# A change to a kernel

A Trainium2 kernel in raw Bass. Each change is traced through the code before it is run; then its result is given, and at the end why.

## The inputs

The reference program's inputs, by name, type and shape:

~~~text
x: float32 [8, 128, 512]
ctx_4096: float32 [8, 128, 512]
mask_BxSxS2_bk0: bool [8, 128, 128]
L0_attn_up_w: float32 [128, 512]
L0_attn_gate_w: float32 [128, 512]
L0_attn_local_point: float32 [128]
L0_attn_local_approx_output: float32 [512, 128]
L0_attn_fuse_weight: float32 [512, 128, 6]
L0_attn_discount_factor: float32 [6]
L0_attn_ffn_gate_w: float32 [1248, 512]
L0_attn_ffn_up_w: float32 [1248, 512]
L0_attn_ffn_down_w: float32 [512, 1248]
L0_xattn_position_bias: float32 [32, 128, 128]
L0_xattn_ln_weight: float32 [512]
L0_xattn_w_q: float32 [4096, 512]
L0_xattn_w_k: float32 [4096, 512]
L0_xattn_w_v: float32 [4096, 512]
L0_xattn_w_out: float32 [512, 4096]
L0_ffn_Wg: float32 [1376, 512]
L0_ffn_Wu: float32 [1376, 512]
L0_ffn_Wd: float32 [512, 1376]
L0_ffn_ag: float32 [1376]
L0_ffn_au: float32 [1376]
L0_ffn_ad: float32 [512]
~~~

## The kernel

This version passes the check below. Parts that the changes do not touch are left out, as marked.

~~~python
from contextlib import ExitStack
import concourse.bass as bass
from concourse import mybir
P = 128
F32 = mybir.dt.float32
F32R = mybir.dt.float32r
U8 = mybir.dt.uint8
U32 = mybir.dt.uint32
I32 = mybir.dt.int32
ALU = mybir.AluOpType
ACT = mybir.ActivationFunctionType
AX_X = mybir.AxisListType.X
BATCH, SEQ, D = 8, 128, 512
HALVES = 2
HB = BATCH // HALVES
N = HB * SEQ
C = D // P
TT = N // P
HEADS = 32
GH = 4
GROUPS = HEADS // GH
# ... lines 22 to 25 left out
F1 = -(-1248 // P)
F3 = -(-1376 // P)
LN_EPS = 1e-5
RMS_EPS = 1e-5
MASKED = 1e30
A1, T1 = 1 + F1, POLY + F1
AX0, TX0 = HALVES * A1, HALVES * T1
A30, T30 = AX0 + HALVES * HEADS, TX0 + HALVES * HEADS
POLY_STEPS = 3 + ORDERS
STAGE_V = 4
# ... lines 36 to 41 stand in the diff
COLS = COL_AU + F3
PEEL1, PEEL3 = 3, 4
SCANS = (GROUPS - 2) * GH
SCAN = F3 * 3 * D // SCANS
assert SCAN * SCANS == F3 * 3 * D and SCAN <= 2 * N
LOW_BITS = 0xFFF
LOOP1, LOOP3 = (F1 - 1 - PEEL1) // 2, (F3 - 1 - PEEL3) // 2
def decoder_kernel(nc, xT, ctxT, x_tok, mask, consts, ad, a1, b1, ax, bx, wv, bias, w3, out):
    with ExitStack() as ctx:
        def sb(name, shape, dt=F32):
            return ctx.enter_context(nc.sbuf_tensor(name, shape, dt))
        def two(name, shape, dt=F32):
            return [sb(f"{name}{i}", shape, dt) for i in range(2)]
        def sem(name):
            return ctx.enter_context(nc.semaphore(name))
# ... lines 57 to 60 left out
        feat_hi, feat_lo = two("feat_hi", [P, C, N], F32R), two("feat_lo", [P, C, N], F32R)
        ctx_hi, ctx_lo = two("ctx_hi", [P, C, N], F32R), two("ctx_lo", [P, C, N], F32R)
        tile_hi, tile_lo = two("tile_hi", [P, N], F32R), two("tile_lo", [P, N], F32R)
        gated = sb("gated", [P, N])
        pair0, pair1 = sb("pair0", [P, 2 * N]), sb("pair1", [P, 2 * N])
        hidden = [pair0[:, 0:N], pair0[:, N:]]
        delta, delta_kept = pair1[:, 0:N], pair1[:, N:]
# ... lines 68 to 77 stand in the diff
        mask_u8 = mask_words[:].bitcast(U8)
        mask_add = sb("mask_add", [P, BATCH, P])
        row_valid = sb("row_valid", [P, BATCH])
        row_max, neg_max = sb("row_max", [P, HB]), sb("neg_max", [P, HB])
        row_sum, row_inv = sb("row_sum", [P, HB]), sb("row_inv", [P, HB])
        resid = sb("resid", [P, HALVES * TT, D])
        normed = sb("normed", [P, TT, D])
# ... lines 85 to 88 left out
        scale, rms_scale = sb("scale", [P, TT]), sb("rms_scale", [P, TT])
        neg_mean = sb("neg_mean", [P, TT])
        exponent = sb("exponent", [P, TT])
        ident = sb("ident", [P, P])
        table_in, table_out = sb("table_in", [P, 1]), sb("table_out", [P, 1])
        bank = [ctx.enter_context(nc.psum_tensor(f"bank{i}", [P, 512], F32)) for i in range(4)]
        acc = [ctx.enter_context(nc.psum_tensor(f"acc{t}", [P, D], F32)) for t in range(TT)]
        a_dma, b_dma = [sem("a_dma0"), sem("a_dma1")], [sem("b_dma0"), sem("b_dma1")]
        gate_dma = sem("gate_dma")
        chunk_dma = [sem(f"chunk_dma{c}") for c in range(C)]
        stage_dma = sem("stage_dma")
        bias_dma = [sem("bias_dma0"), sem("bias_dma1")]
        const_dma, mask_dma, resid_dma, out_dma = sem("const_dma"), sem("mask_dma"), sem("resid_dma"), sem("out_dma")
        a_hi_ok, a_lo_ok, b_hi_ok, b_lo_ok = sem("a_hi_ok"), sem("a_lo_ok"), sem("b_hi_ok"), sem("b_lo_ok")
        stage_hi_ok, stage_lo_ok = sem("stage_hi_ok"), sem("stage_lo_ok")
        tile_hi_ok, tile_lo_ok = sem("tile_hi_ok"), sem("tile_lo_ok")
        feat_hi_ok, feat_lo_ok = sem("feat_hi_ok"), sem("feat_lo_ok")
        first_mm = sem("first_mm")
        a_used = sem("a_used")
        b_used = sem("b_used")
        score_mm, prob_t_mm, pv_mm, v_mm = sem("score_mm"), sem("prob_t_mm"), sem("pv_mm"), sem("v_mm")
        feat_mm = sem("feat_mm")
        acc_full = sem("acc_full")
        silu_ok, hidden_ok = sem("silu_ok"), sem("hidden_ok")
        poly_ok, ratio_in, ratio_ok = sem("poly_ok"), sem("ratio_in"), sem("ratio_ok")
        q_ok, k_ok, v_ok = sem("q_ok"), sem("k_ok"), sem("v_ok")
        biased_ok, masked_ok, neg_max_ok, exp_ok = sem("biased_ok"), sem("masked_ok"), sem("neg_max_ok"), sem("exp_ok")
        inv_ok, prob_ok, prob_t_ok = sem("inv_ok"), sem("prob_ok"), sem("prob_t_ok")
# ... lines 117 to 122 stand in the diff
        last_stats = sem("last_stats")
        last_moments, last_scale = sem("last_moments"), sem("last_scale")
        last_sum, last_offset, last_act_ok = sem("last_sum"), sem("last_offset"), sem("last_act_ok")
        last_ok, last_out_dma = sem("last_ok"), sem("last_out_dma")
        table_in_ok = sem("table_in_ok")
        ident_set, ident_ok = sem("ident_set"), sem("ident_ok")
        block = ctx.enter_context(nc.Block())
        def staged(k):
            return C + k
        @block.sync
        def _(sp):
            def load_a(n, par, src):
                if not isinstance(n, int) or n >= 2:
                    sp.wait_ge(a_lo_ok, n)
# ... lines 137 to 141 left out
            def load_bias(g, par, src):
                if not isinstance(g, int) or g >= 2:
                    sp.wait_ge(biased_ok, (g - 1) * GH)
                sp.dma_start(bias_sb[par][:], src).then_inc(bias_dma[par], 16)
            sp.dma_start(a_raw[0][:, 0:C * P], a1[0][:, 0:C * P]).then_inc(gate_dma, 16)
            for c in range(1, C):
                sp.dma_start(stage[:, c * N:(c + 1) * N], xT[0][:, c * N:(c + 1) * N]).then_inc(chunk_dma[c], 16)
            sp.dma_start(a_raw[0][:, C * P:], a1[0][:, C * P:]).then_inc(a_dma[0], 16)
# ... lines 150 to 170 left out
            def load_piece(k, par):
                sp.wait_ge(piece_free, k + 1)
                sp.dma_start(pair0[:, 0:SCAN] if par == 0 else pair1[:, 0:SCAN],
                             pieces[:, bass.ds(k * SCAN, SCAN)]).then_inc(piece_dma[par], 16)
# ... lines 175 to 201 left out
            for t in range(TT - 1):
                sp.wait_ge(last_act_ok, t + 1)
                sp.dma_start(out[1, t], resid[:, TT + t, :]).then_inc(last_out_dma, 16)
            sp.wait_ge(last_ok, 1)
            sp.dma_start(out[1, TT - 1][:P // 2], resid[:P // 2, 2 * TT - 1, :]).then_inc(last_out_dma, 16)
            sp.wait_ge(last_out_dma, (TT + 1) * 16)
        @block.gpsimd
        def _(pool):
            pool.memset(ident[:], 0.0).then_inc(ident_set, 1)
            pool.wait_ge(ident_set, 1)
            pool.memset(exponent[:], -0.5)
            pool.affine_select(out=ident[:], in_=ident[:], compare_op=ALU.not_equal, fill=1.0, base=0,
                               pattern=[[-1, P]], channel_multiplier=1).then_inc(ident_ok, 1)
# ... lines 215 to 217 left out
            def load_stage(k, src):
                pool.wait_ge(stage_lo_ok, k + staged(-1))
# ... lines 220 to 227 left out
            def scales(p):
                pool.wait_ge(moments_ok, p + 1)
                ins = inverse_root(scale[:], variance, LN_EPS)
                if p < 2:
                    for factor in (variance, rms_scale[:]):
# ... lines 233 to 235 left out
                        ins = pool.tensor_tensor(rms_scale[:], factor, scale[:], ALU.mult)
                    ins.then_inc(root_step, 1)
                    roots[0] += 1
                    pool.wait_ge(root_step, roots[0])
                    ins = inverse_root(rms_scale[:], rms_scale[:], RMS_EPS)
                ins.then_inc(scale_ok, 1)
            load_stage(1, xT[1])
# ... lines 243 to 248 stand in the diff
            for h in range(HALVES):
                load_stage(h * GROUPS + (STAGE_V + 1), wv[1])
                scales(1 + h)
                with pool.Fori(1, GROUPS) as i:
                    load_stage(i + (h * GROUPS + STAGE_V + 1), wv[i + 1])
                if h == 0:
                    pool.wait_ge(top_ok, 1)
                    pool.partition_all_reduce(piece_all[:, 1:2], piece_all[:, 0:1], P, bass.bass_isa.ReduceOp.max).then_inc(all_ok, 1)
                    pool.wait_ge(all_ok, 1)
                    pool.tensor_copy(low_flag[:], piece_all[:, 1:2]).then_inc(flag_ok, 1)
            def add_scaled(p, t):
                pool.wait_ge(acc_read, p * TT + t + 1)
                x = resid[:, (p % 2) * TT + t, :]
                pool.tensor_tensor(x, normed[:, t, :], x, ALU.add).then_inc(acc_sum, 1)
# ... lines 263 to 266 left out
            for t in range(TT):
                pool.wait_ge(part_ok, t + 1)
                pool.dma_start(out[0, t], resid[:, t, :]).then_inc(out_dma, 16)
            for t in range(TT - 1):
                add_scaled(5, t)
            for t in range(TT):
                pool.wait_ge(last_moments, t + 1)
                inverse_root(scale[:, t:t + 1], moments[:, t, 1:2], LN_EPS).then_inc(last_scale, 1)
            pool.wait_ge(out_dma, TT * 16)
        @block.tensor
        def _(pe):
            def passes(out_ap, w_hi, w_lo, x_hi, x_lo, start, stop):
                products = [(w_hi, x_hi)] + [(w_hi, x_lo)] * (x_lo is not None) + [(w_lo, x_hi)] * (w_lo is not None)
                for k, (w, x) in enumerate(products):
                    mm = pe.matmul(out_ap, w, x, start=start and k == 0, stop=stop and k == len(products) - 1,
                                   skip_group_check=True)
                return mm
            def project(bank_, par, which, half, x_hi=feat_hi, x_lo=feat_lo, low=True):
                for c in range(C):
                    mm = passes(bank_[:], a_hi[par][:, which, c, :], a_lo[par][:, which, c, :] if low else None,
                                x_hi[half][:, c, :], x_lo[half][:, c, :], c == 0, c == C - 1)
                return mm
            def down(m, par, part, first=False, last=False, low=True):
                pe.wait_ge(b_lo_ok, m + 1)
                pe.wait_ge(tile_lo_ok, m + 1)
                for t in range(TT):
                    if first and part > 0:
                        pe.wait_ge(acc_read, (part - 1) * TT + t + 1)
                    rows = slice(t * P, (t + 1) * P)
                    mm = passes(acc[t][:], tile_hi[par][:, rows], tile_lo[par][:, rows], b_hi[par][:],
                                b_lo[par][:] if low else None,
                                first, last)
                    if last and t < TT - 1:
                        mm.then_inc(acc_full, 1)
                mm.then_inc(b_used, 1)
            def transposes(p, c, bank_, src):
                pe.wait_ge(operand_ok, (p + 1) * TT)
# ... lines 304 to 311 stand in the diff
                mm.then_inc(v_mm, 1)
            def gate(a, par, half, done, low=True):
                pe.wait_ge(a_lo_ok, a + 2)
                pe.wait_ge(silu_ok, done)
                project(bank[0], par, 0, half, low=low).then_inc(first_mm, 1)
            def up(par, half, done, low=True):
                pe.wait_ge(hidden_ok, done)
                project(bank[1], par, 1, half, low=low).then_inc(a_used, 1)
            pe.wait_ge(ident_ok, 1)
            for h in range(HALVES):
                a0, t0, s0 = h * A1, h * T1, h * F1
# ... lines 323 to 326 left out
                if h == 0:
                    pe.wait_ge(a_lo_ok, 1)
                    for c in range(C):
                        pe.wait_ge(stage_lo_ok, c + 1)
                        mm = passes(bank[0][:], a_hi[0][:, 0, c, :], a_lo[0][:, 0, c, :],
                                    feat_hi[0][:, c, :], feat_lo[0][:, c, :], c == 0, c == C - 1)
                    mm.then_inc(first_mm, 1)
                    pe.wait_ge(a_lo_ok, 2)
                else:
                    pe.wait_ge(a_lo_ok, a0 + 2)
                    pe.wait_ge(stage_lo_ok, staged(1))
                    pe.wait_ge(silu_ok, s0)
                    project(bank[0], a0 % 2, 0, h).then_inc(first_mm, 1)
                    pe.wait_ge(hidden_ok, s0)
                project(bank[1], a0 % 2, 1, h).then_inc(a_used, 1)
                if h > 0:
                    down(t0 - 1, (t0 - 1) % 2, h - 1, last=True)
                pe.wait_ge(a_lo_ok, a0 + 3)
                pe.wait_ge(poly_ok, h * POLY_STEPS + 1)
                project(bank[0], (a0 + 1) % 2, 0, h).then_inc(first_mm, 1)
                pe.wait_ge(poly_ok, h * POLY_STEPS + 4)
                pe.wait_ge(tile_lo_ok, t0 + 1)
                project(bank[1], (a0 + 1) % 2, 1, h).then_inc(a_used, 1)
# ... lines 350 to 358 left out
            f, a, h = F1 - 1, 2 * A1 - 1, 1
            transposes(0, 0, bank[2], normed)
            gate(a, a % 2, h, s0 + f)
            transposes(0, 1, bank[3], normed)
            up(a % 2, h, s0 + f)
            pe.wait_ge(feat_lo_ok, 1)
            transposes(0, 2, bank[2], normed)
# ... lines 366 to 451 stand in the diff
                    gate(a, (A30 + h * F3 + sf) % 2, h, done, low=low)
# ... lines 453 to 466 stand in the diff
                gate(A30 + 2, A30 % 2, 0, s0 + 2, low=low)
                down(T30, T30 % 2, 4, first=True, low=low)
                up(A30 % 2, 0, s0 + 2, low=low)
                down(T30 + 1, (T30 + 1) % 2, 4, low=low)
                for f in range(3, PEEL3):
                    step3(f, f, 0)
                with pe.Fori(0, LOOP3) as i:
# ... lines 474 to 480 left out
                pe.wait_ge(feat_lo_ok, 3 * C + 1)
                transposes(3, 2, bank[2], x1)
                pe.wait_ge(feat_lo_ok, 3 * C + 2)
# ... lines 484 to 486 left out
                pe.wait_ge(feat_lo_ok, 4 * C)
# ... lines 488 to 505 left out
        def _(act):
            act.dma_start(stage[:, 0:N], xT[0][:, 0:N]).then_inc(chunk_dma[0], 16)
            act.wait_ge(table_in_ok, 1)
            act.activation(table_out[:], table_in[:], ACT.Exp)
            def split_a(n, par):
                act.wait_ge(a_dma[par], n * 8 + (16 - 8 * par))
                if not isinstance(n, int) or n >= 2:
                    act.wait_ge(a_used, n - 1)
                act.activation(a_hi[par][:].rearrange("p w c k -> p (w c k)"), a_raw[par][:], ACT.Copy).then_inc(a_hi_ok, 1)
            def split_b(m, par):
# ... lines 516 to 518 left out
                act.activation(b_hi[par][:], b_raw[par][:], ACT.Copy).then_inc(b_hi_ok, 1)
            def split_stage(k, hi):
                act.wait_ge(stage_dma, k * 16)
                act.activation(hi[:].rearrange("p c n -> p (c n)"), stage[:], ACT.Copy).then_inc(stage_hi_ok, 1)
            def tile_from(m, par, src):
                if not isinstance(m, int) or m >= 2:
                    act.wait_ge(b_used, m - 1)
                act.activation(tile_hi[par][:], src, ACT.Copy).then_inc(tile_hi_ok, 1)
            def silu(a, done, last_block, f):
                act.wait_ge(first_mm, a + 1)
                act.wait_ge(hidden_ok, done)
                if last_block:
                    act.activation(gated[:], bank[0][:], ACT.Silu, scale=const[:, bass.ds(f + COL_AG, 1)]).then_inc(silu_ok, 1)
                else:
                    act.activation(gated[:], bank[0][:], ACT.Silu).then_inc(silu_ok, 1)
            def feed(a, apar, m, mpar, done, last_block=False, f=0, split_next=True, between=None):
# ... lines 535 to 540 left out
                act.wait_ge(hidden_ok, done + 1)
                tile_from(m, mpar, hidden[mpar])
            def chunk(p, c, bank_):
                act.wait_ge(feat_mm, p * C + c + 1)
                if p < 2:
                    act.activation(feat_hi[p % 2][:, c, :], bank_[:], ACT.Copy,
                                   scale=const[:, COL_LNW + c:COL_LNW + c + 1]).then_inc(feat_hi_ok, 1)
                else:
# ... lines 549 to 555 stand in the diff
            act.wait_ge(gate_dma, 16)
            split_half_a(0)
            for c in range(C):
                act.wait_ge(chunk_dma[c], 16)
                act.activation(feat_hi[0][:, c, :], stage[:, c * N:(c + 1) * N], ACT.Copy).then_inc(stage_hi_ok, 1)
            act.wait_ge(a_dma[0], 16)
            split_half_a(1)
            act.wait_ge(const_dma, 16)
            act.wait_ge(ratio_in, 1)
            act.activation(ratio[:], ratio_log[:], ACT.Exp).then_inc(ratio_ok, 1)
            for h in range(HALVES):
                a0, t0, s0 = h * A1, h * T1, h * F1
# ... lines 568 to 572 left out
                act.wait_ge(a_used, a0 + 1)
# ... lines 574 to 583 left out
                act.wait_ge(hidden_ok, s0 + 1)
# ... lines 585 to 592 left out
            a, m, done = 2 * A1 - 1, TX0 - 1, HALVES * F1 - 1
            chunk(0, 0, bank[2])
            silu(a, done, False, 0)
            chunk(0, 1, bank[3])
            split_a(a + 1, (a + 1) % 2)
            chunk(0, 2, bank[2])
            split_b(m, m % 2)
# ... lines 600 to 605 stand in the diff
                n = g * GH + j
                if behind == 0:
                    split_stage(STAGE_V + 1, wv_hi)
                act.wait_ge(first_mm, n + (AX0 + 1))
                if behind >= 1:
                    act.wait_ge(score_mm, n)
                act.activation(q_sb[:], bank[0][:], ACT.Copy).then_inc(q_ok, 1)
                split_a(n + (AX0 + 1), (AX0 + j + 1) % 2)
# ... lines 614 to 620 stand in the diff
                    tile_from(n + (TX0 - 1), (TX0 + j - 1) % 2, bank[1][:])
                if has_values:
                    copy_values(n + (HB + 1), bank[3], 1 - gpar, j)
                if feature_part is not None:
                    chunk(feature_part, j, bank[2])
                exponentials(n)
                if j == GH - 1 and has_next:
                    act.wait_ge(v_mm, n + (HB + 1))
                    act.wait_ge(stage_dma, g * 16 + 16 * (STAGE_V + 2))
                    act.activation(wv_hi[:].rearrange("p c n -> p (c n)"), stage[:], ACT.Copy).then_inc(stage_hi_ok, 1)
            def copy_probs(n, behind=2):
                act.wait_ge(prob_t_mm, n)
                if behind >= 2:
                    act.wait_ge(pv_mm, n - 1)
                act.activation(prob_t[:], bank[2][:], ACT.Copy).then_inc(prob_t_ok, 1)
            def exponentials(n):
                act.wait_ge(neg_max_ok, n + 1)
# ... lines 638 to 644 stand in the diff
                head(0, j, 0, behind=min(j, 2))
            with act.Fori(0, (GROUPS - 2) // 2) as i:
                for e in (1, 2):
                    for j in range(GH):
                        head(i * 2 + e, j, e % 2)
            for j in range(GH):
                head(GROUPS - 1, j, 1, feature_part=1)
# ... lines 652 to 659 left out
            s0 = HALVES * F1
# ... lines 661 to 667 left out
            act.wait_ge(pv_mm, HN)
            tile_from(T30 - 1, (T30 - 1) % 2, bank[3][:])
            split_b(T30, T30 % 2)
            act.wait_ge(hidden_ok, s0 + 1)
# ... lines 672 to 687 left out
            act.wait_ge(hidden_ok, s0 + f + 1)
# ... lines 689 to 697 left out
            for t in range(TT - 1):
                act.wait_ge(last_offset, t + 1)
                x = resid[:, TT + t, :]
                act.activation(x, x, ACT.Identity, scale=scale[:, t:t + 1], bias=neg_mean[:, t:t + 1]).then_inc(last_act_ok, 1)
# ... lines 702 to 704 left out
        def _(dve):
            def low(out_ap, whole, high):
# ... lines 707 to 782 left out
            def normalise(p, k):
# ... lines 784 to 793 left out
                if p < 2:
                    after_steps()
                    for t in range(TT):
                        dve.tensor_scalar(normed[:, t, :], resid[:, (p % 2) * TT + t, :], rms_scale[:, t:t + 1], None,
                                          ALU.mult).then_inc(operand_ok, 1)
            dve.memset(table_in[:], 0.0).then_inc(table_in_ok, 1)
            def split_half_a(which):
                dve.wait_ge(a_hi_ok, which + 1)
                low(a_lo[0][:, which].rearrange("p c k -> p (c k)"), a_raw[0][:, which * C * P:(which + 1) * C * P],
                    a_hi[0][:, which].rearrange("p c k -> p (c k)").bitcast(F32)).then_inc(a_lo_ok, 1)
            split_half_a(0)
            for c in range(C):
                dve.wait_ge(stage_hi_ok, c + 1)
                low(feat_lo[0][:, c, :], stage[:, c * N:(c + 1) * N], feat_hi[0][:, c, :].bitcast(F32)).then_inc(stage_lo_ok, 1)
# ... lines 808 to 812 left out
            for h in range(HALVES):
                a0, t0, s0, p0 = h * A1, h * T1, h * F1, h * POLY_STEPS
# ... lines 815 to 818 left out
                dve.wait_ge(first_mm, a0 + 1)
                dve.tensor_scalar(delta, bank[0][:], const[:, COL_POINT:COL_POINT + 1], None, ALU.subtract).then_inc(poly_ok, 1)
                dve.wait_ge(poly_ok, p0 + 1)
                dve.tensor_tensor(delta_kept, delta, delta, ALU.mult).then_inc(poly_ok, 1)
                dve.wait_ge(poly_ok, p0 + 2)
                dve.scalar_tensor_tensor(out=delta_kept, in0=delta_kept, scalar=THD ** 2, in1=delta,
                                         op0=ALU.is_le, op1=ALU.mult).then_inc(poly_ok, 1)
                if h == 0:
                    dve.wait_ge(ratio_ok, 1)
                dve.wait_ge(a_used, a0 + 1)
                if h > 0:
                    dve.wait_ge(tile_lo_ok, t0)
                tile_rest(t0, t0 % 2, bank[1][:])
                dve.scalar_tensor_tensor(out=hidden[(t0 + 1) % 2], in0=bank[1][:], scalar=ratio[:, 0:1], in1=delta,
                                         op0=ALU.mult, op1=ALU.mult).then_inc(poly_ok, 1)
# ... lines 834 to 836 left out
                for m in range(1, POLY):
                    if m + 1 < POLY:
                        dve.wait_ge(poly_ok, p0 + 3 + m)
                        dve.wait_ge(tile_lo_ok, t0 + m)
                        dve.scalar_tensor_tensor(out=hidden[(t0 + m + 1) % 2], in0=hidden[(t0 + m) % 2],
                                                 scalar=ratio[:, m:m + 1], in1=(delta if m < KEEP_ORDER else delta_kept),
                                                 op0=ALU.mult, op1=ALU.mult).then_inc(poly_ok, 1)
# ... lines 844 to 847 left out
                product(a0 + 1, s0, t0 + POLY, (t0 + POLY) % 2, False, 0)
                split_b(t0 + POLY, (t0 + POLY) % 2)
                dve.wait_ge(hidden_ok, s0 + 1)
                tile_rest(t0 + POLY, (t0 + POLY) % 2, hidden[(t0 + POLY) % 2])
                if h == 0:
                    step1(1, 1, after=lambda: split_stage(1, feat_hi[1], feat_lo[1]))
                    step1(2, 2, after=lambda: split_stage(2, ctx_hi[0], ctx_lo[0]))
# ... lines 855 to 860 stand in the diff
                    step1(2, 2, before=lambda: normalise(0, 0))
                with dve.Fori(0, LOOP1) as i:
# ... lines 863 to 868 stand in the diff
            chunk(0, 1, bank[3])
            split_a(a + 1, (a + 1) % 2)
            product(a, done, m, m % 2, False, 0)
            chunk(0, 2, bank[2])
            split_b(m, m % 2)
            dve.wait_ge(hidden_ok, done + 1)
            tile_rest(m, m % 2, hidden[m % 2])
            chunk(0, 3, bank[3])
            def head(g, j, gpar, half, behind=2, feature_part=None, has_next=True, past_half=None, before=None):
                n = g * GH + j
                if behind == 0:
                    split_stage(STAGE_V + 1, wv_hi, wv_lo)
                if behind >= 1:
                    divide(n, half if past_half is None else past_half)
                split_a(n + (AX0 + 1), (AX0 + j + 1) % 2)
                if behind >= 1:
                    split_b(n + (TX0 - 1), (TX0 + j - 1) % 2)
                if before is not None:
                    before()
                dve.wait_ge(score_mm, n + 1)
                dve.wait_ge(bias_dma[gpar], g * 8 + (16 - 8 * gpar))
                dve.tensor_tensor(score[:], bank[0][:].rearrange("p (b k) -> p b k", b=HB),
                                  bias_sb[gpar][:, j * SEQ:(j + 1) * SEQ].unsqueeze(1).broadcast_to([P, HB, SEQ]),
                                  ALU.add).then_inc(biased_ok, 1)
                dve.wait_ge(mask_ok, 2)
                dve.wait_ge(biased_ok, n + 1)
                for b in range(HB):
                    ins = dve.tensor_tensor_reduce(score[:, b, :], score[:, b, :], mask_add[:, half * HB + b, :], 1.0, -3e38,
                                                   ALU.add, ALU.max, row_max[:, b:b + 1])
                ins.then_inc(masked_ok, 1)
                dve.wait_ge(masked_ok, n + 1)
                dve.tensor_scalar(neg_max[:], row_max[:], -1.0, None, ALU.mult).then_inc(neg_max_ok, 1)
                if behind >= 1:
                    tile_rest(n + (TX0 - 1), (TX0 + j - 1) % 2, bank[1][:])
                if feature_part is not None:
                    chunk(feature_part, j, bank[2])
                if j == GH - 1 and has_next:
                    split_stage(g + (STAGE_V + 2), wv_hi, wv_lo)
            def look_at(k, par):
                dve.wait_ge(piece_dma[par], k * 8 + (16 - 8 * par))
                dve.tensor_scalar(piece[par], piece[par], LOW_BITS, None, ALU.bitwise_and).then_inc(piece_bits, 1)
                dve.wait_ge(piece_bits, k + 1)
                dve.tensor_reduce(piece_top[:, bass.ds(k, 1)], piece[par], AX_X, ALU.max).then_inc(piece_free, 1)
            def divide(n, half):
                dve.wait_ge(exp_ok, n)
                dve.reciprocal(row_inv[:], row_sum[:]).then_inc(inv_ok, 1)
# ... lines 915 to 921 stand in the diff
            for j in range(GH):
                head(0, j, 0, 0, behind=min(j, 2), before=ends.get(j))
            with dve.Fori(0, (GROUPS - 2) // 2) as i:
                for e in (1, 2):
                    for j in range(GH):
                        head(i * 2 + e, j, e % 2, 0,
                             before=lambda: look_at(i * (2 * GH) + ((e - 1) * GH + j), j % 2))
            dve.wait_ge(piece_free, SCANS + 2)
            dve.tensor_reduce(piece_all[:, 0:1], piece_top[:], AX_X, ALU.max).then_inc(top_ok, 1)
# ... lines 931 to 944 left out
            s0 = HALVES * F1
# ... lines 946 to 954 left out
            dve.wait_ge(hidden_ok, s0 + 1)
# ... lines 956 to 970 left out
            dve.wait_ge(hidden_ok, s0 + f + 1)
# ... lines 972 to 980 left out
            last = TT - 1
            for t in range(TT):
# ... lines 983 to 986 left out
                dve.tensor_tensor(normed[:, t, :], acc[t][:], ad_sb[:], ALU.mult).then_inc(acc_read, 1)
            x = resid[:, TT + last, :]
            dve.wait_ge(acc_read, 6 * TT)
            dve.tensor_tensor(x, normed[:, last, :], x, ALU.add).then_inc(last_sum, 1)
            def measured(t):
# ... lines 992 to 995 left out
                dve.bn_stats(stats[:, t, :], resid[:, TT + t, :]).then_inc(last_stats, 1)
                dve.wait_ge(last_stats, t + 1)
                dve.bn_aggr(moments[:, t, :], stats[:, t, :]).then_inc(last_moments, 1)
            def offset(t):
                dve.wait_ge(last_scale, t + 1)
                dve.scalar_tensor_tensor(out=neg_mean[:, t:t + 1], in0=moments[:, t, 0:1], scalar=-1.0,
                                         in1=scale[:, t:t + 1], op0=ALU.mult, op1=ALU.mult).then_inc(last_offset, 1)
# ... lines 1003 to 1007 left out
            dve.tensor_scalar(x, x, moments[:, last, 0:1], scale[:, last:TT], ALU.subtract, ALU.mult).then_inc(last_ok, 1)
# ... lines 1009 to 1013 left out
def kernel(**inputs):
# ... lines 1015 to 1018 left out
    def feature_major(x):
        return x.reshape(HALVES, N, C, P).transpose(0, 3, 2, 1).reshape(HALVES, P, C * N)
# ... lines 1021 to 1023 left out
    def out_maps(w, tiles):
        w = np.concatenate([w.T, np.zeros((tiles * P - w.shape[1], D), w.dtype)])
        return w.reshape(tiles, P, D)
    def columns(v, tiles):
        v = np.concatenate([v, np.zeros(tiles * P - v.shape[0], v.dtype)])
        return v.reshape(tiles, P).T
    def pair(w0, w1, tiles):
        return np.concatenate([in_maps(w0, tiles), in_maps(w1, tiles)], axis=2)
# ... lines 1032 to 1038 stand in the diff
            columns(g["L0_attn_local_point"], 1), columns(g["L0_xattn_ln_weight"], C),
            np.broadcast_to(g["L0_attn_discount_factor"], (P, ORDERS)),
            columns(g["L0_ffn_ag"], F3), columns(g["L0_ffn_au"], F3)], axis=1),
        "ad": np.broadcast_to(g["L0_ffn_ad"], (P, D)),
        "a1": np.concatenate([pair(g["L0_attn_gate_w"], g["L0_attn_up_w"], 1),
                              pair(g["L0_attn_ffn_gate_w"], g["L0_attn_ffn_up_w"], F1)]),
        "b1": np.concatenate([out_maps(g["L0_attn_local_approx_output"], 1)]
                             + [out_maps(g["L0_attn_fuse_weight"][:, :, m], 1) for m in range(ORDERS)]
# ... lines 1047 to 1058 left out
~~~

## The check

Each version is built for the chip and then run in the instruction-level simulator with its race detector on. The run must end, and the outputs must be finite and agree with the reference within bounds. A version can fail by a data race, a semaphore race, a deadlock, NaN or inf, wrong values, a read of memory that it has not written, or a refusal by the build. The simulator fills memory that was never written with NaN and refuses most reads of bytes that still belong to an earlier tile. The race detector takes semaphore waits and drains, with what follows from them, as order. Queue order serves between TensorE's matmuls and transposes, except in the row-tile case below; on another engine it does not order a compute instruction's write after an earlier compute instruction's read, whatever the distance. It also counts as data races, when nothing orders them, two engines on one PSUM bank and 32-partition quadrant, reads included; two matmuls from different row tiles of one tiling mode into one bank and quadrant; and two Pool instructions in which different Q7 cores both read or both write the same 16 partitions, the cores being counted from each operand's start partition. A wait on an engine's compute instruction covers its earlier compute instructions. Most reads of SBUF or PSUM bytes last written under another tensor's name are refused, padding included.

## Change 1, to the kernel above

~~~diff
--- before.py
+++ after.py
@@ -36,6 +36,7 @@
 LAST_A, LAST_T = A30 + HALVES * F3 - 1, T30 + HALVES * F3 - 1
 HN = HALVES * HEADS
 PART_END = [T1 - 1, TX0 - 1, TX0 + HEADS - 1, T30 - 1, T30 + F3 - 1, LAST_T]
+FEW = P // HB
 COL_POINT, COL_LNW, COL_DISC = 0, 1, 1 + C
 COL_AG = COL_DISC + ORDERS
 COL_AU = COL_AG + F3
@@ -68,10 +69,12 @@
         piece = [pair0[:, 0:SCAN].bitcast(I32), pair1[:, 0:SCAN].bitcast(I32)]
         piece_top, piece_all = sb("piece_top", [P, SCANS]), sb("piece_all", [P, 2])
         low_flag = sb("low_flag", [P, 1], I32)
+        value_rows = sb("value_rows", [P, HB])
+        many, keys_flag = sb("many", [P, BATCH + 2]), sb("keys_flag", [P, 1], I32)
         ratio_log, ratio = sb("ratio_log", [P, ORDERS]), sb("ratio", [P, ORDERS])
         q_sb, k_sb = sb("q_sb", [P, N]), sb("k_sb", [P, N])
         v_sb = two("v_sb", [P, HB, GH * P])
-        score, prob = sb("score", [P, HB, P]), sb("prob", [P, HB, P])
+        score, prob = sb("score", [P, HB, P]), sb("prob", [P, N])
         prob_t = sb("prob_t", [P, HB * P])
         bias_sb = two("bias_sb", [P, GH * P])
         mask_words = sb("mask_words", [P, BATCH, SEQ // 4], U32)
@@ -117,6 +120,8 @@
         mask_ok = sem("mask_ok")
         acc_read, acc_sum, moments_ok, scale_ok = sem("acc_read"), sem("acc_sum"), sem("moments_ok"), sem("scale_ok")
         ln_step, operand_ok, part_ok = sem("ln_step"), sem("operand_ok"), sem("part_ok")
+        rows_in, value_rows_ok = sem("rows_in"), sem("value_rows_ok")
+        many_ok, keys_flag_ok = sem("many_ok"), sem("keys_flag_ok")
         piece_dma = [sem("piece_dma0"), sem("piece_dma1")]
         piece_free, piece_bits, top_ok, all_ok, flag_ok = sem("piece_free"), sem("piece_bits"), sem("top_ok"), sem("all_ok"), sem("flag_ok")
         root_step = sem("root_step")
@@ -243,6 +248,11 @@
             for h in range(HALVES):
                 pool.dma_start(resid[:, h * TT:(h + 1) * TT, :], x_tok[h]).then_inc(resid_dma, 16)
             load_stage(2, ctxT[0])
+            pool.wait_ge(many_ok, 2)
+            pool.partition_all_reduce(many[:, BATCH + 1:BATCH + 2], many[:, BATCH:BATCH + 1], P,
+                                      bass.bass_isa.ReduceOp.max).then_inc(many_ok, 1)
+            pool.wait_ge(many_ok, 3)
+            pool.tensor_copy(keys_flag[:], many[:, BATCH + 1:BATCH + 2]).then_inc(keys_flag_ok, 1)
             load_stage(3, ctxT[1])
             load_stage(STAGE_V, wv[0])
             scales(0)
@@ -304,8 +314,8 @@
                 for t in range(TT):
                     mm = pe.transpose(bank_[:, t * P:(t + 1) * P], src[:, t, c * P:(c + 1) * P], ident[:])
                 mm.then_inc(feat_mm, 1)
-            def values(bank_, b, half):
-                cols = slice(b * P, (b + 1) * P)
+            def values(bank_, b, half, few):
+                cols = slice(N - P, N) if few else slice(b, N, HB)
                 for c in range(C):
                     mm = passes(bank_[:], ctx_hi[half][:, c, cols], ctx_lo[half][:, c, cols],
                                 wv_hi[:, c, :], wv_lo[:, c, :], c == 0, c == C - 1)
@@ -366,86 +376,111 @@
             down(TX0 - 2, (TX0 - 2) % 2, h)
             pe.wait_ge(feat_lo_ok, 2)
             transposes(0, 3, bank[3], normed)
-            pe.wait_ge(stage_lo_ok, staged(STAGE_V))
-            for b in range(HB):
-                pe.wait_ge(feat_lo_ok, C - 1 + b % 2)
-                if b >= 2:
-                    pe.wait_ge(v_ok, b - 1)
-                values(bank[2 + b % 2], b, 0)
-            def head(g, j, gpar, half, next_half, behind=2, feature_part=None, features_done=0,
-                     part=2, out_first=False, out_last=False):
-                n, apar = g * GH + j, (AX0 + j) % 2
-                pe.wait_ge(a_lo_ok, n + (AX0 + 2))
-                if behind >= 1:
-                    pe.wait_ge(biased_ok, n)
-                else:
-                    pe.wait_ge(silu_ok, HALVES * F1)
-                project(bank[0], apar, 0, half).then_inc(first_mm, 1)
-                if behind >= 2:
-                    pe.wait_ge(tile_lo_ok, n + (TX0 - 1))
-                elif behind == 1:
-                    pe.wait_ge(k_ok, n)
-                else:
-                    pe.wait_ge(hidden_ok, HALVES * F1)
-                project(bank[1], apar, 1, half, ctx_hi, ctx_lo).then_inc(a_used, 1)
-                if behind == 0:
-                    down(TX0 - 1, (TX0 - 1) % 2, 1, last=True)
-                if behind >= 1:
-                    if features_done:
-                        pe.wait_ge(feat_lo_ok, features_done)
-                    turn_probs(n, bank[2], behind)
-                if next_half is not None:
-                    pe.wait_ge(stage_lo_ok, g + staged(STAGE_V + 1))
-                    pe.wait_ge(v_ok, n + HB)
-                    values(bank[3], j, next_half)
-                pe.wait_ge(q_ok, n + 1)
-                pe.wait_ge(k_ok, n + 1)
+            def attention(few):
+                pe.wait_ge(stage_lo_ok, staged(STAGE_V))
                 for b in range(HB):
-                    cols = slice(b * SEQ, (b + 1) * SEQ)
-                    mm = pe.matmul(bank[0][:, cols], q_sb[:, cols], k_sb[:, cols], start=True, stop=True)
-                mm.then_inc(score_mm, 1)
-                if behind >= 1:
-                    weigh_values(n, j, gpar, bank[1])
-                if feature_part is not None:
-                    transposes(feature_part, j, bank[2], normed if feature_part < 2 else resid[:, 0:TT, :])
-                if behind >= 2:
-                    down(n + (TX0 - 2), (TX0 + j) % 2, part, first=out_first, last=out_last)
-            def turn_probs(n, bank_, behind=2):
-                pe.wait_ge(prob_ok, n)
-                if behind >= 2:
-                    pe.wait_ge(prob_t_ok, n - 1)
-                else:
-                    pe.wait_ge(v_ok, HB)
-                for b in range(HB):
-                    mm = pe.transpose(bank_[:, b * SEQ:(b + 1) * SEQ], prob[:, b, :], ident[:])
-                mm.then_inc(prob_t_mm, 1)
-            def weigh_values(n, j, gpar, bank_):
-                pe.wait_ge(prob_t_ok, n)
-                pe.wait_ge(v_ok, n + ((HB - j) if j else 0))
-                vpar, hh = (gpar, j - 1) if j else (1 - gpar, GH - 1)
-                for b in range(HB):
-                    mm = pe.matmul(bank_[:, b * SEQ:(b + 1) * SEQ], v_sb[vpar][:, b, hh * P:(hh + 1) * P],
-                                   prob_t[:, b * SEQ:(b + 1) * SEQ], start=True, stop=True)
-                mm.then_inc(pv_mm, 1)
-            pe.wait_ge(feat_lo_ok, C)
-            for j in range(GH):
-                head(0, j, 0, 0, 0, behind=min(j, 2), out_first=(j == 2))
-            with pe.Fori(0, (GROUPS - 2) // 2) as i:
-                for e in (1, 2):
-                    for j in range(GH):
-                        head(i * 2 + e, j, e % 2, 0, 0)
-            for j in range(GH):
-                head(GROUPS - 1, j, 1, 0, 1, feature_part=1, features_done=C + j)
-            pe.wait_ge(feat_lo_ok, 2 * C)
-            for j in range(GH):
-                head(GROUPS, j, 0, 1, 1, part=2 + (j >= 2), out_first=(j == 2), out_last=(j == 1),
-                     features_done=2 * C if j == 0 else 0)
-            with pe.Fori(0, (GROUPS - 2) // 2) as i:
-                for e in (1, 2):
-                    for j in range(GH):
-                        head(i * 2 + (GROUPS + e), j, e % 2, 1, 1, part=3)
-            for j in range(GH):
-                head(2 * GROUPS - 1, j, 1, 1, None, part=3, feature_part=2, features_done=2 * C + j)
+                    pe.wait_ge(feat_lo_ok, C - 1 + b % 2)
+                    if few and b >= 2:
+                        pe.sem_inc(v_mm, 1)
+                        continue
+                    if b >= 2:
+                        pe.wait_ge(v_ok, b - 1)
+                    values(bank[2 + b % 2], b, 0, few)
+                def head(g, j, gpar, half, next_half, behind=2, feature_part=None, features_done=0,
+                         part=2, out_first=False, out_last=False):
+                    n, apar = g * GH + j, (AX0 + j) % 2
+                    pe.wait_ge(a_lo_ok, n + (AX0 + 2))
+                    if behind >= 1:
+                        pe.wait_ge(biased_ok, n)
+                    else:
+                        pe.wait_ge(silu_ok, HALVES * F1)
+                    project(bank[0], apar, 0, half).then_inc(first_mm, 1)
+                    if behind >= 2:
+                        pe.wait_ge(tile_lo_ok, n + (TX0 - 1))
+                    elif behind == 1:
+                        pe.wait_ge(k_ok, n)
+                    else:
+                        pe.wait_ge(hidden_ok, HALVES * F1)
+                    project(bank[1], apar, 1, half, ctx_hi, ctx_lo).then_inc(a_used, 1)
+                    if behind == 0:
+                        down(TX0 - 1, (TX0 - 1) % 2, 1, last=True)
+                    if behind >= 1:
+                        if features_done:
+                            pe.wait_ge(feat_lo_ok, features_done)
+                        turn_probs(n, bank[2], behind)
+                    if next_half is not None:
+                        pe.wait_ge(stage_lo_ok, g + staged(STAGE_V + 1))
+                        pe.wait_ge(v_ok, n + HB)
+                        if few and j > 0:
+                            pe.sem_inc(v_mm, 1)
+                        else:
+                            values(bank[3], j, next_half, few)
+                    pe.wait_ge(q_ok, n + 1)
+                    pe.wait_ge(k_ok, n + 1)
+                    for b in range(HB):
+                        keys = slice((b + 1) * SEQ - (FEW if few else SEQ), (b + 1) * SEQ)
+                        mm = pe.matmul(bank[0][:, keys], q_sb[:, b * SEQ:(b + 1) * SEQ], k_sb[:, keys], start=True, stop=True)
+                    mm.then_inc(score_mm, 1)
+                    if behind >= 1:
+                        weigh_values(n, j, gpar, bank[1])
+                    if feature_part is not None:
+                        transposes(feature_part, j, bank[2], normed if feature_part < 2 else resid[:, 0:TT, :])
+                    if behind >= 2:
+                        down(n + (TX0 - 2), (TX0 + j) % 2, part, first=out_first, last=out_last)
+                def turn_probs(n, bank_, behind=2):
+                    pe.wait_ge(prob_ok, n)
+                    if behind >= 2:
+                        pe.wait_ge(prob_t_ok, n - 1)
+                    else:
+                        pe.wait_ge(v_ok, HB)
+                    if few:
+                        mm = pe.transpose(bank_[:, 0:P], prob[:, N - P:], ident[:])
+                    else:
+                        for b in range(HB):
+                            mm = pe.transpose(bank_[:, b * SEQ:(b + 1) * SEQ], prob[:, b:N:HB], ident[:])
+                    mm.then_inc(prob_t_mm, 1)
+                def weigh_values(n, j, gpar, bank_):
+                    pe.wait_ge(prob_t_ok, n)
+                    pe.wait_ge(v_ok, n + ((HB - j) if j else 0))
+                    vpar, hh = (gpar, j - 1) if j else (1 - gpar, GH - 1)
+                    for b in range(HB):
+                        turned = prob_t[:, 0:SEQ] if few else prob_t[:, b * SEQ:(b + 1) * SEQ]
+                        mm = pe.matmul(bank_[:, b * SEQ:(b + 1) * SEQ], v_sb[vpar][:, b, hh * P:(hh + 1) * P], turned,
+                                       start=True, stop=True)
+                    mm.then_inc(pv_mm, 1)
+                pe.wait_ge(feat_lo_ok, C)
+                for j in range(GH):
+                    head(0, j, 0, 0, 0, behind=min(j, 2), out_first=(j == 2))
+                with pe.Fori(0, (GROUPS - 2) // 2) as i:
+                    for e in (1, 2):
+                        for j in range(GH):
+                            head(i * 2 + e, j, e % 2, 0, 0)
+                for j in range(GH):
+                    head(GROUPS - 1, j, 1, 0, 1, feature_part=1, features_done=C + j)
+                pe.wait_ge(feat_lo_ok, 2 * C)
+                for j in range(GH):
+                    head(GROUPS, j, 0, 1, 1, part=2 + (j >= 2), out_first=(j == 2), out_last=(j == 1),
+                         features_done=2 * C if j == 0 else 0)
+                with pe.Fori(0, (GROUPS - 2) // 2) as i:
+                    for e in (1, 2):
+                        for j in range(GH):
+                            head(i * 2 + (GROUPS + e), j, e % 2, 1, 1, part=3)
+                for j in range(GH):
+                    head(2 * GROUPS - 1, j, 1, 1, None, part=3, feature_part=2, features_done=2 * C + j)
+                pe.wait_ge(feat_lo_ok, 3 * C)
+                pe.wait_ge(biased_ok, HN)
+                gate(A30, A30 % 2, 0, HALVES * F1)
+                turn_probs(HN, bank[2])
+                pe.wait_ge(tile_lo_ok, T30 - 1)
+                up(A30 % 2, 0, HALVES * F1)
+                weigh_values(HN, 0, 0, bank[3])
+                down(T30 - 2, T30 % 2, 3)
+            pe.wait_ge(keys_flag_ok, 1)
+            many_keys = pe.value_load(keys_flag[0:1, 0:1], min_val=0, max_val=1)
+            with pe.If(many_keys > 0):
+                attention(False)
+            with pe.Else():
+                attention(True)
             def last_block(low):
                 def step3(f, sf, h, first=False):
                     a, t, done = f + (A30 + h * F3), f + (T30 + h * F3 - 1), f + (HALVES * F1 + h * F3)
@@ -453,14 +488,6 @@
                     up((A30 + h * F3 + sf) % 2, h, done, low=low)
                     down(t, (T30 + h * F3 - 1 + sf) % 2, 4 + h, first=first, low=low)
                 s0 = HALVES * F1
-                pe.wait_ge(feat_lo_ok, 3 * C)
-                pe.wait_ge(biased_ok, HN)
-                gate(A30, A30 % 2, 0, s0, low=low)
-                turn_probs(HN, bank[2])
-                pe.wait_ge(tile_lo_ok, T30 - 1)
-                up(A30 % 2, 0, s0, low=low)
-                weigh_values(HN, 0, 0, bank[3])
-                down(T30 - 2, T30 % 2, 3)
                 gate(A30 + 1, (A30 + 1) % 2, 0, s0 + 1, low=low)
                 down(T30 - 1, (T30 - 1) % 2, 3, last=True)
                 up((A30 + 1) % 2, 0, s0 + 1, low=low)
@@ -549,7 +576,7 @@
                     act.activation(feat_hi[p % 2][:, c, :], bank_[:], ACT.Copy).then_inc(feat_hi_ok, 1)
             def copy_values(count, bank_, vpar, b):
                 act.wait_ge(v_mm, count)
-                act.activation(v_sb[vpar][:, b, :], bank_[:], ACT.Copy).then_inc(v_ok, 1)
+                act.activation(v_sb[vpar][:, b, :], bank_[:], ACT.Copy, scale=value_rows[:, b:b + 1]).then_inc(v_ok, 1)
             def split_half_a(which):
                 act.activation(a_hi[0][:, which].rearrange("p c k -> p (c k)"), a_raw[0][:, which * C * P:(which + 1) * C * P],
                                ACT.Copy).then_inc(a_hi_ok, 1)
@@ -600,6 +627,7 @@
             act.wait_ge(hidden_ok, done + 1)
             tile_from(m, m % 2, hidden[m % 2])
             chunk(0, 3, bank[3])
+            act.wait_ge(value_rows_ok, 1)
             for b in range(HB):
                 copy_values(b + 1, bank[2 + b % 2], 0, b)
             def head(g, j, gpar, behind=2, feature_part=None, has_values=True, has_next=True):
@@ -614,7 +642,8 @@
                 if behind >= 1:
                     split_b(n + (TX0 - 1), (TX0 + j - 1) % 2)
                 act.wait_ge(a_used, n + (AX0 + 1))
-                act.activation(k_sb[:], bank[1][:], ACT.Copy).then_inc(k_ok, 1)
+                act.activation(k_sb[:].rearrange("p (b k) -> p b k", b=HB),
+                               bank[1][:].rearrange("p (k b) -> p b k", b=HB), ACT.Copy).then_inc(k_ok, 1)
                 if behind >= 1:
                     copy_probs(n, behind)
                     act.wait_ge(pv_mm, n)
@@ -638,7 +667,7 @@
                 if not isinstance(n, int) or n >= 1:
                     act.wait_ge(prob_t_mm, n)
                 for b in range(HB):
-                    e = act.activation(prob[:, b, :], score[:, b, :], ACT.Exp, bias=neg_max[:, b:b + 1],
+                    e = act.activation(prob[:, b:N:HB], score[:, b, :], ACT.Exp, bias=neg_max[:, b:b + 1],
                                        accum_out=row_sum[:, b:b + 1])
                 e.then_inc(exp_ok, 1)
             for j in range(GH):
@@ -855,6 +884,9 @@
                     dve.wait_ge(mask_dma, 32)
                     dve.tensor_scalar(mask_add[:], mask_u8, 1.0, MASKED, ALU.subtract, ALU.mult).then_inc(mask_ok, 1)
                     dve.tensor_reduce(row_valid[:], mask_u8, AX_X, ALU.max).then_inc(mask_ok, 1)
+                    dve.tensor_reduce(many[:, 0:BATCH], mask_u8[:, :, 0:SEQ - FEW], AX_X, ALU.max).then_inc(many_ok, 1)
+                    dve.wait_ge(many_ok, 1)
+                    dve.tensor_reduce(many[:, BATCH:BATCH + 1], many[:, 0:BATCH], AX_X, ALU.max).then_inc(many_ok, 1)
                     dve.wait_ge(resid_dma, 32)
                 else:
                     step1(1, 1, before=lambda: variances(0), after=lambda: split_stage(STAGE_V, wv_hi, wv_lo))
@@ -863,6 +895,13 @@
                     for j in range(2):
                         step1(i * 2 + (PEEL1 + j), PEEL1 + j)
                 if h == 0:
+                    dve.wait_ge(ident_ok, 1)
+                    dve.tensor_reduce(value_rows[:], ident[:].rearrange("p (k b) -> p b k", b=HB), AX_X,
+                                      ALU.max).then_inc(rows_in, 1)
+                    dve.wait_ge(rows_in, 1)
+                    dve.wait_ge(many_ok, 3)
+                    dve.tensor_scalar(value_rows[:], value_rows[:], many[:, BATCH + 1:BATCH + 2], None,
+                                      ALU.max).then_inc(value_rows_ok, 1)
                     step1(F1 - 1, F1 - 1, after=lambda: split_stage(3, ctx_hi[1], ctx_lo[1]))
             a, m, done = 2 * A1 - 1, TX0 - 1, HALVES * F1 - 1
             chunk(0, 0, bank[2])
@@ -915,7 +954,8 @@
                 dve.wait_ge(inv_ok, n * 2 - 1)
                 dve.tensor_tensor(row_inv[:], row_inv[:], row_valid[:, half * HB:(half + 1) * HB], ALU.mult).then_inc(inv_ok, 1)
                 dve.wait_ge(inv_ok, n * 2)
-                dve.tensor_tensor(prob[:], prob[:], row_inv[:].unsqueeze(2).broadcast_to([P, HB, SEQ]), ALU.mult).then_inc(prob_ok, 1)
+                by_key = prob[:].rearrange("p (k b) -> p k b", b=HB)
+                dve.tensor_tensor(by_key, by_key, row_inv[:].unsqueeze(1).broadcast_to([P, SEQ, HB]), ALU.mult).then_inc(prob_ok, 1)
             dve.wait_ge(tile_lo_ok, TX0)
             dve.sem_inc(piece_free, 2)
             ends = {1: lambda: residual(1), 2: lambda: variances(1), 3: lambda: normalise(1, 1)}
@@ -1032,7 +1072,7 @@
     wv = g["L0_xattn_w_v"].reshape(GROUPS, GH * P, C, P).transpose(0, 3, 2, 1).reshape(GROUPS, P, C * GH * P)
     arrays = {
         "xT": feature_major(g["x"]),
-        "ctxT": feature_major(g["ctx_4096"]),
+        "ctxT": feature_major(g["ctx_4096"].reshape(HALVES, HB, SEQ, D).transpose(0, 2, 1, 3)),
         "x_tok": g["x"].reshape(HALVES, TT, P, D).transpose(0, 2, 1, 3),
         "mask": np.ascontiguousarray(g["mask_BxSxS2_bk0"].transpose(1, 0, 2)).view(np.uint32),
         "consts": np.concatenate([
~~~

### Trace

1. The hunks in order.
- `FEW = P // HB` = 32 (HB=4, N=512, C=4, HN=64).
- New tiles `value_rows` [128,4], `many` [128,10], `keys_flag` [128,1] I32; `prob` becomes [128,512].
- New semaphores `rows_in`, `value_rows_ok`, `many_ok`, `keys_flag_ok`.
- Pool: all-reduce of `many[:,8:9]` into `many[:,9:10]`, copy to `keys_flag`.
- PE `values`: columns `b:N:HB` or 384:512.
- PE attention under `If`/`Else`; `few` replaces some `values` by `pe.sem_inc(v_mm, 1)`, writes 32 score columns per batch into `bank[0]`, transposes once into `bank[2]`.
- The HN tail moves out of `last_block`.
- ACT: scale on `copy_values`, wait `value_rows_ok`, rearranged `k_sb` copy, strided `prob` output.
- DVE: `many` reduces, `value_rows`, key-major `divide`.
- Host: `ctxT` becomes key-major.

2. Does `many_ok` count in order? DVE's first reduce gives 1; DVE waits 1; the second gives 2. Pool waits 2, the all-reduce gives 3, and Pool and DVE both wait 3. Each increment stands behind a wait on the previous value, so every wait has one meeting increment. Columns 0 to 9 of `many` are each written before their read. `mask_u8` is read after `dve.wait_ge(mask_dma, 32)`. The cross-core read of column 9 by Pool's `tensor_copy` is behind `pool.wait_ge(many_ok, 3)`.

3. Can that chain deadlock? Pool stops at `many_ok` 2 after `load_stage(2)`. DVE reaches the reduces after `split_stage(2)`, which needs only loads 1 and 2. Pool then needs nothing more from DVE to reach 3, so `dve.wait_ge(many_ok, 3)` is met. `load_stage(3)` is delayed, not blocked; its consumer `split_stage(3)` stands after that DVE wait. The graph has no cycle.

4. `value_rows`. `ident` is read after `ident_ok`. The view "p (k b) -> p b k" with max over k gives 1 where p % 4 == b. `tensor_scalar` max with the flag follows `rows_in` and `many_ok` 3, so all ones when many=1. Both operands are fp32 SBUF starting at partition 0. ACT waits `value_rows_ok` before its first scaled copy. `keys_flag` reaches PE behind `keys_flag_ok`; mask bytes of 0 or 1 fit `max_val=1`.

5. Which branch runs? `many` = 1 if any query sees a key below 96. The mask data is not printed. The name `mask_BxSxS2_bk0` does not state its pattern. Both branches are traced.

6. Branch `attention(False)`, values. Context column = k·4+b. `slice(b, N, HB)` selects the 128 keys of batch b in order, as the stationary operand; `bank` row = key, the same content as before, scaled by 1. The K projection writes `bank[1]` column k·4+b; the ACT copy reads "(k b)" and writes "(b k)", so `k_sb[:, b*128+k]` is restored. The keys slice is (b+1)·128−128 : (b+1)·128, the old `cols`. `prob[:, b:N:HB]` is written by Exp, scaled by `row_inv` broadcast [P,128,4] along k, and transposed from the same stride into `bank[2][:, b*128:]`. The four strided writes are disjoint elements. The stationary column step is 4 elements; the Trainium skill, "TensorE: Matmul & The Clock Gate", limits the step only for fast weight load, to −1023..1024. The waits in this branch are those of the old text, and the values agree.

7. The moved tail. The lines run at the end of `attention`, directly before `last_block`, with all waits carried along: `feat_lo_ok` 12, `biased_ok` 64, `tile_lo_ok` T30−1. `low` now defaults to True, which adds the `a_lo` product; `gate` waits `a_lo_ok` ≥ a+2 in both cases. The call site of `last_block` and DVE's split of that tile are left out. `turn_probs(64)` writes `bank[2]` after `prob_t_ok` 63 and `feat_lo_ok` 12; `weigh_values(64,0,0)` waits `v_ok` 64, uses `v_sb[1]`, hh=3.

8. Branch `attention(True)`, `v_mm` at the start. b=0: matmuls into `bank[2]`, increment on completion. b=1: matmuls into `bank[3]`, increment on completion. b=2, 3: `pe.sem_inc(v_mm, 1)` with `continue`, and the `v_ok` wait dropped. The only wait before them is `feat_lo_ok` 3 or 4, already met. The Trainium skill, "PSUM — Partial Sum Buffer", warns that an increment executed by the sequencer can fire while earlier matmuls are still in flight. ACT's `wait_ge(v_mm, 1)` can thus be met by the b=0 matmul or by the b=2 `sem_inc`, and ACT would read `bank[2]` under the writing matmul. In this branch that is a semaphore race, met on the first `copy_values`.

9. The later `sem_inc` in `head`. n=0: `v_ok` ≥ 4, real `values(bank[3])` makes `v_mm` 5. n=1: `v_ok` ≥ 5 means ACT's copy with count 5 finished, so the `sem_inc` to 6 is ordered after increment 5. The same holds for j=2, 3 and for a later head, n=29: `v_ok` 33, then 34. `bank[3]` keeps its contents until the next j=0, which waits `v_ok` ≥ n+4. These close; only step 8's pair is unordered.

10. Other points of the `few` branch. `bank[0]` columns outside the keys hold Q, finite, and are masked by −1e30 to probability 0. `prob[:, 384:]` covers keys 96..127 for all batches, row (k−96)·4+b, matching `values` rows, and `value_rows` zeroes the other batches. `copy_probs` still reads all of `bank[2]`: columns 128:512 hold earlier values or feature data, written under the same name. With b=2, 3 ACT re-reads `bank[2]`, `bank[3]`; `turn_probs(1)` waits `v_ok` 4 before overwriting. The arithmetic is consistent.

11. Counts across the branches. `v_mm`: 4 plus one per head with `next_half`, 60, in both. `score_mm`, `prob_t_mm`, `pv_mm` get 64 each in both, so ACT and DVE, which do not branch, see equal totals. SBUF growth is 15 words per partition; `prob` keeps 2 KiB.

12. Weighing. Branch many=1 shows no fault; its riskiest access is the strided `prob` transpose, closed by `pe.wait_ge(prob_ok, n)`, and the PSUM re-read of `bank[1]`, closed by `act.wait_ge(a_used, ...)`. Branch many=0 carries the unordered `v_mm` increments of step 8 on every run that takes it. The change is built around a mask that opens only the last 32 keys, which suggests the check's mask selects that branch, though the data is unprinted. The forecast is a semaphore race on `v_mm` at the first value copies, with a pass as the alternative if the mask is general.

Verdict before the run: it fails with a semaphore race (chance of passing: 40 in 100).

### Result

The version failed with a semaphore race.

~~~text
SemaphoreRace: Activation (I-8101) waits for semaphore $132 v_mm >= 1, which can be met by PE (I-4400) (incremented it to 1) and also by PE (I-4415) (incremented it to 3): on hardware the wait may pass after either.
~~~

## Trying a fix

Step 8 found this fault. Activation I-8101 is the first `copy_values` wait, PE I-4400 the b=0 matmul that makes `v_mm` 1, and PE I-4415 the b=2 `pe.sem_inc`, counted as 3. The repair here holds both bare increments until the real copies are done.

~~~diff
--- before.py
+++ after.py
@@ -382,4 +382,5 @@
                     pe.wait_ge(feat_lo_ok, C - 1 + b % 2)
                     if few and b >= 2:
+                        pe.wait_ge(v_ok, b)
                         pe.sem_inc(v_mm, 1)
                         continue
~~~

`v_ok` 2 means ACT has passed its waits for `v_mm` 1 and 2, so the b=2 increment comes after both; `v_ok` 3 does the same for b=3. The old bound `b - 1` would leave the b=1 matmul open. ACT reaches `v_ok` 2 from the two real matmuls, so no cycle arises, and totals stay. The increments in `head` already wait for `v_ok`. A later fault in the `few` branch, hidden until now, is the remaining risk. Chance of passing: 86 in 100.

The patched version passed the check.

The run confirms that holding the opening `sem_inc` calls behind `v_ok` clears the reported race and that no fault it hid stops this run; the patched version was not run on a chip. The patch cures the fault and keeps the skipped `values`. TensorE now waits for ACT's copies, though landed matmuls would be enough.

## Why change 1 failed

For a wait for at least a count, an uncounted increment is safe when it is ordered after that wait or after the increments the wait counted. The opening `pe.sem_inc(v_mm, 1)` had neither order.

The Trainium skill, "PSUM — Partial Sum Buffer", shows the early increment for a nop and puts semaphore operations in the same class. On a chip, ScalarE could then read `bank[2]` while TensorE writes it, which that page calls a collision with wrong data (not run).

Before the change these `v_mm` increments rode on matmuls, which complete in order.

The trace in hindsight. Step 8 decided the case and holds. The failing run settles the doubt of steps 5 and 12: the increment to 3 came from the skipped `values`, so the mask selects `attention(True)`. Step 12 had guessed this from the shape of the change, the mask data being unprinted.

Step 9 closed the `sem_inc` in `head` through `pe.wait_ge(v_ok, n + HB)`. The failing run stopped earlier; the patched version left those lines as they were and passed, which bears step 9 out. Step 7 rested on left-out lines, the `last_block` call site and DVE's split. The trace named no second fault, and the passing run showed none. The branch `attention(False)` was not taken on this mask, so step 6 remains a reading of the code.

To carry over. Where a branch skips an instruction and keeps the count with a bare `pe.sem_inc`, check each wait on that semaphore that does not count this increment: the increment must be ordered after that wait, or after the increments which that wait counts.
